# A change to a kernel

A Trainium2 kernel in Tile for eight cores. Each change is traced through the code before it is run; then its result is given, and at the end why.

## The inputs

From the reference program:

~~~python
kernel_name = 'mk_conv_preact_d2_conv_nchw256_cc35da'
~~~

The reference program's inputs, by name, type and shape, before any split over the cores:

~~~text
x: bfloat16 [8, 256, 64, 64]
L0_conv_w_qkv: bfloat16 [768, 256, 1, 1]
L0_conv_w_dw: bfloat16 [768, 1, 5, 5]
L0_conv_w_pw: bfloat16 [768, 8, 1, 1]
L0_conv_w_proj: bfloat16 [256, 512, 1, 1]
L1_conv_qkv_w: bfloat16 [768, 256]
L1_conv_out_w: bfloat16 [256, 256]
L1_conv_proj_lw: bfloat16 [64, 64]
L1_conv_proj_lb: bfloat16 [64]
~~~

## The kernel

This version passes the check below. Parts that the changes do not touch are left out, as marked.

~~~python
from contextlib import ExitStack
import concourse.bass as bass
import concourse.tile as tile
from concourse import mybir
from concourse.masks import make_identity
BF = mybir.dt.bfloat16
F32 = mybir.dt.float32
U32 = mybir.dt.uint32
AF = mybir.ActivationFunctionType
ALU = mybir.AluOpType
AX = mybir.AxisListType
PSUM = bass.MemoryType.PSUM
DRAM = bass.MemoryType.DRAM
class Evac:
    def __init__(self, nc, act_every=2):
        self.nc = nc
        self.load = [0.0, 0.0]
    def pick(self, cols):
        d = self.load[0] + cols / 0.96 + 130
        a = self.load[1] + cols / 1.2 + 200
        if d <= a:
            self.load[0] = d
            return 0
        self.load[1] = a
        return 1
    def add(self, eng, ns):
        self.load[eng] += ns
    def cols(self, ap):
        n = 1
        for s in ap.shape[1:]:
            n *= s
        return n
    def copy(self, out, in_):
        if self.pick(self.cols(in_)) == 0:
            self.nc.vector.tensor_copy(out, in_)
        else:
            self.nc.scalar.activation(out, in_, AF.Copy)
    def relu(self, out, in_):
        if self.pick(self.cols(in_)) == 0:
            self.nc.vector.tensor_scalar_max(out, in_, 0.0)
        else:
            self.nc.scalar.activation(out, in_, AF.Relu)
def bcast(ap, dims):
    return ap
def group_norm(nc, ev, pool, pspool, src, dst, gmat, tag):
    st = pool.tile([128, 2, 8, 6], F32, name=tag + "st")
    mv = pool.tile([128, 2, 2], F32, name=tag + "mv")
    for t in range(2):
        for k in range(8):
            nc.vector.bn_stats(st[:, t, k, :], src[:, t, k * 512:(k + 1) * 512])
        nc.vector.bn_aggr(mv[:, t, :], st[:, t, :, :].rearrange("p a b -> p (a b)"))
    return gn_finish(nc, pool, pspool, mv, gmat, tag)
def gn_finish(nc, pool, pspool, mv, gmat, tag, moments=None):
    s = moments
    if s is None:
        s = pool.tile([128, 2, 2], F32, name=tag + "s")
# ... lines 57 to 59 left out
    gp = pspool.tile([128, 512], F32, name=tag + "gp", tag="mm")
    nc.tensor.matmul(gp[:, 0:4], gmat[:], s[:].rearrange("p a b -> p (a b)"), start=True, stop=True)
    g = pool.tile([128, 2, 2], F32, name=tag + "g")
    nc.vector.tensor_copy(g[:].rearrange("p a b -> p (a b)"), gp[:, 0:4])
    sc = pool.tile([128, 2], F32, name=tag + "sc")
    bi = pool.tile([128, 2], F32, name=tag + "bi")
    var = pool.tile([128, 2], F32, name=tag + "var")
# ... lines 67 to 72 left out
def load_wT(nc, ev, pool, pspool, ident, src_rows, nrow_tiles, ncol_tiles, dst, tag):
    for t in range(nrow_tiles):
        w = pool.tile([128, ncol_tiles * 128], BF, name=tag + "w", tag="wload", bufs=3)
        for po, n, ap in src_rows(t):
            nc.sync.dma_start(out=w[po:po + n, :], in_=ap)
        pt = pspool.tile([128, 4, 128], BF, name=tag + "pt", tag="mm")
        for c in range(ncol_tiles):
            nc.tensor.transpose(pt[:, c, :], w[:, c * 128:(c + 1) * 128], ident[:])
        ev.copy(dst[:, 0:ncol_tiles, t * 128:(t + 1) * 128], pt[:, 0:ncol_tiles, :])
PITCH = 16
ROWS = 68
PH = PITCH * ROWS
QP = 4 * PH
def stage_l0(tc, nc, ev, ins, cst, x, x1, gst):
# ... lines 87 to 89 left out
    with (
        tc.tile_pool(name="l0w", bufs=1) as wp,
        tc.tile_pool(name="l0d", bufs=1, space=DRAM) as dp,
        tc.tile_pool(name="l0o", bufs=1) as op_,
    ):
        wqkvT = wp.tile([128, 2, 768], BF, name="wqkvT")
        wprojT = wp.tile([128, 4, 256], BF, name="wprojT")
        aggq = op_.tile([128, 8, 1024], BF, name="aggq")
        qr = op_.tile([128, 2, QP], BF, name="qr")
        a1 = op_.tile([128, 2, 256], BF, name="a1")
        irep8 = op_.tile([128, 128, 8], BF, name="irep8")
        nc.gpsimd.tensor_copy(irep8[:], ident[:].unsqueeze(2).to_broadcast([128, 128, 8]))
        with (
            tc.tile_pool(name="l0a", bufs=1) as ap_,
            ExitStack() as banks,
        ):
            ps = banks.enter_context(tc.tile_pool(name="l0ps", bufs=6, space=PSUM))
            pkv = banks.enter_context(tc.tile_pool(name="l0kv", bufs=1, space=PSUM))
            dwt = ap_.tile([128, 6, 25], BF, name="dwt")
            pwt = ap_.tile([128, 6, 8], BF, name="pwt")
# ... lines 110 to 115 left out
            wraw = ap_.tile([128, 6, 256], BF, name="wraw", tag="wraw", bufs=1)
# ... lines 117 to 120 left out
            wpraw = ap_.tile([128, 2, 512], BF, name="wpraw")
            nc.sync.dma_start(out=wpraw[:], in_=ins["L0_conv_w_proj"][:, :, 0, 0].rearrange("(t q) c -> q t c", q=128))
            for t in range(6):
                pt = ps.tile([128, 2, 128], BF, name="wpt", tag="mm")
# ... lines 125 to 142 left out
            mom = ap_.tile([128, 2, 2], F32, name="mom1")
            st = ap_.tile([128, 12, 6], F32, name="g1st")
            mv = ap_.tile([128, 2, 2], F32, name="g1mv")
            acc = ap_.tile([128, 2], F32, name="g1acc")
# ... lines 147 to 150 left out
            junk = ap_.tile([128, 2048], BF, name="g1junk", tag="akv", bufs=2)
# ... lines 152 to 161 left out
            xn = ap_.tile([128, 2, 4096], BF, name="xn")
# ... lines 163 to 166 left out
            pwx = ap_.tile([128, 6, 2, 8], BF, name="pwx")
            for hh in range(2):
                nc.vector.tensor_scalar(pwx[:, :, hh, :], pwt[:], cst["parity"][:, hh:hh + 1], None, op0=ALU.mult)
            dwrep = ap_.tile([128, 48, 25], BF, name="dwrep")
            pwrep = ap_.tile([128, 48, 16], BF, name="pwrep")
            irep = ap_.tile([128, 8, 8, 16], BF, name="irep", tag="ln", bufs=1)
            nc.vector.tensor_copy(irep[:], ident[:].rearrange("p (s c) -> p s c", c=16).unsqueeze(2).to_broadcast([128, 8, 8, 16]))
            pwr = ap_.tile([128, 6, 8, 16], BF, name="pwr")
            nc.vector.tensor_copy(pwr[:], pwx[:].rearrange("p t a b -> p t (a b)").unsqueeze(2).to_broadcast([128, 6, 8, 16]))
            for t in range(6):
                pa = ps.tile([128, 512], F32, name="pa", tag="mm")
# ... lines 178 to 185 left out
            dall = ap_.tile([128, 240, 4], BF, name="dall")
            dv = dwrep[:].rearrange("p s (y d) -> p (s y) d", d=5)
            for wm in range(4):
                eng = nc.vector if wm < 3 else nc.gpsimd
                for dx in range(5):
# ... lines 191 to 193 left out
                    elif wm == 3:
                        dtmp = ap_.tile([128, 240], BF, name="dtmp", tag="dtmp", bufs=1)
# ... lines 196 to 200 left out
            qstore = dp.tile([6, 128, QP], BF, name="qstore")
            kv1 = pkv.tile([128, 2, 129], F32, name="kv1")
            kv2 = pkv.tile([128, 2, 129], F32, name="kv2")
            order = [4, 2, 5, 3, 0, 1]
            kvbufs = [ap_.tile([128, 512 + 2], BF, name=f"k1_{i}") for i in range(4)]
# ... lines 206 to 208 left out
            akv = [ap_.tile([128, 8, 4, 257], BF, name=f"akv{i}", tag="akv", bufs=2) for i in range(2)]
            for b in akv:
                nc.gpsimd.memset(b[:, :, :, 256:257], 1.0)
            qpt = [ap_.tile([128, QP], BF, name=f"qp{i}") for i in range(2)]
            def zero_pads(q):
                v = q.rearrange("p (f h b) -> p f h b", f=4, b=PITCH)
                nc.gpsimd.memset(v[:, :, 0:2, :], 0.0)
                nc.gpsimd.memset(v[:, :, 66:68, :], 0.0)
            wins = {}
            cws = {}
            def proj_tile(idx):
# ... lines 220 to 224 left out
                for ch in range(8):
                    pp = ps.tile([128, 512], F32, name="pp", tag="mm")
# ... lines 227 to 230 left out
                win = ap_.tile([128, 8, PH], BF, name="win", tag="win", bufs=2)
                for j in range(8):
                    ph = (j - 2) % 4
                    sh = (j - 2) // 4
                    src = qstore[t].rearrange("(s c) f -> c s f", c=16)
                    eng = nc.sync if j % 2 == 0 else nc.gpsimd
                    eng.dma_start(out=win[j * 16:(j + 1) * 16, :, :], in_=src[:, :, ph * PH + sh: ph * PH + PH + sh])
                wz = win[:].rearrange("p s (h b) -> p s h b", b=PITCH)
# ... lines 239 to 241 left out
                cw = ap_.tile([128, 8, 20, 16], BF, name="cw", tag="cw", bufs=2)
# ... lines 243 to 247 left out
            def conv_kv(idx):
# ... lines 249 to 253 left out
                for m in range(8):
                    pc = ps.tile([128, 512], F32, name="pc", tag="mm")
                    for s in range(8):
# ... lines 257 to 263 left out
                        if s == 3:
                            yield
                    o = dst[:, m, :, (0 if isk else 128):(128 if isk else 256)].rearrange("p w (s o) -> p s w o", s=8)
                    i = pc[:].rearrange("p (s w o) -> p s w o", s=8, w=4)
                    (ev.relu if isk else ev.copy)(o, i)
                    yield
            def CONVW(win, s, r0):
                return win[:, s, r0 * 16:(r0 + 8) * 16]
            def kv2_acc(half):
                b = akv[half]
                for m in range(8):
                    for w in range(4):
                        nc.tensor.matmul(kv2[:, half, :], b[:, m, w, 0:128], b[:, m, w, 128:257],
                                         start=(m == 0 and w == 0 and half == 0), stop=(m == 7 and w == 3), skip_group_check=True)
            def conv_q(t, nh):
                win, cw = wins[t], cws[t]
                wv = win[:].rearrange("p s (h b) -> p s h b", b=PITCH)
                for pr in range(4):
                    pc = ps.tile([128, 512], F32, name="pq", tag="mm")
# ... lines 283 to 293 left out
            def kv1_tiles(lo, hi):
                for t in range(lo, hi):
                    pk = ps.tile([128, 512], F32, name="pk", tag="mm")
                    for c in range(2):
                        nc.tensor.matmul(pk[:], xn[:, c, t * 128:(t + 1) * 128], wqkvT[:, c, 256:768], start=(c == 0), stop=(c == 1))
                    b = kvbufs[t % 4]
                    ev.relu(b[:, 0:256], pk[:, 0:256])
                    ev.copy(b[:, 256:514].rearrange("p (a v) -> p a v", a=2)[:, :, 0:128], pk[:, 256:512].rearrange("p (a v) -> p a v", a=2))
                    for hf in range(2):
                        nc.tensor.matmul(kv1[:, hf, :], b[:, hf * 128:(hf + 1) * 128], b[:, 256 + hf * 129:256 + (hf + 1) * 129],
                                         start=(t == 0 and hf == 0), stop=(t == 31), skip_group_check=True)
            def fold(kv, hf, woff, tag, dst):
                m1 = ap_.tile([128, 128], BF, name=tag + "m", tag="m1", bufs=2)
                nc.vector.tensor_tensor(m1[:], kv[:, hf, 0:128], mask8[:], op=ALU.mult)
                yield
                pt = ps.tile([128, 128], BF, name=tag + "t", tag="mm")
                nc.tensor.transpose(pt[:], m1[:], ident[:])
                m1T = ap_.tile([128, 128], BF, name=tag + "mT", tag="m1T", bufs=2)
                nc.vector.tensor_copy(m1T[:], pt[:])
                yield
                pa = ps.tile([128, 256], F32, name=tag + "a", tag="mm")
                nc.tensor.matmul(pa[:], m1T[:], wprojT[:, woff + hf, :], start=True, stop=True)
                ev.copy(dst, pa[:])
            def scaled(q, pr, direct):
                if direct:
                    nc.vector.tensor_tensor(q, q, pr[:], op=ALU.mult)
                else:
                    rb = ap_.tile([128, 512], BF, name="rb", tag="rb", bufs=2)
                    nc.scalar.activation(rb[:], pr[:], AF.Copy)
                    nc.vector.tensor_tensor(q, q, rb[:], op=ALU.mult)
            def branch1():
                ksc = ap_.tile([128, 2, 32], BF, name="ksc")
# ... lines 326 to 334 left out
                for bk in range(2):
                    rc = ap_.tile([128, 512], BF, name="rc1", tag="rc2", bufs=2)
                    rcs.append(rc)
                    pd = ps.tile([128, 512], F32, name="pd1", tag="mm")
# ... lines 339 to 342 left out
                    ln = ap_.tile([128, 512], F32, name="ln1", tag="ln", bufs=1)
# ... lines 344 to 346 left out
                for j in range(8):
                    for hf in range(2):
                        pr = ps.tile([128, 512], F32, name="pr1", tag="mm")
# ... lines 350 to 355 left out
            def branch2_w():
                a2 = ap_.tile([128, 2, 256], BF, name="a2")
                ks2 = ap_.tile([128, 2], BF, name="ks2")
# ... lines 359 to 361 left out
                irep2 = ap_.tile([128, 4, 2, 4, 16], BF, name="irep2")
                for tt in range(4):
                    nc.gpsimd.tensor_copy(irep2[:, tt, :, :, :], ident[:, tt * 32:(tt + 1) * 32].rearrange("p (s o) -> p s o", s=2).unsqueeze(2).to_broadcast([128, 2, 4, 16]))
                a2r = ap_.tile([128, 8, 256], BF, name="a2r")
                pk = ps.tile([128, 8], F32, name="pk2", tag="mm")
                for t in range(0, 8, 2):
                    pa = ps.tile([128, 2, 256], F32, name="pa2", tag="mm")
# ... lines 369 to 376 left out
                kr = ap_.tile([128, 8], F32, name="kr")
                nc.vector.tensor_copy(kr[:], pk[:])
                yield
                ksc2 = ap_.tile([128, 8, 32], BF, name="ksc2")
# ... lines 381 to 387 left out
            def branch2_q(nh):
                pd = ps.tile([128, 512], F32, name="pd2", tag="mm")
# ... lines 390 to 392 left out
                ln = ap_.tile([128, 512], F32, name="ln2", tag="ln", bufs=1)
                rc = ap_.tile([128, 512], BF, name="rc2", tag="rc2", bufs=2)
# ... lines 395 to 397 left out
                for t in range(8):
                    pr = ps.tile([128, 512], F32, name="pr2", tag="mm")
# ... lines 400 to 404 left out
            def final():
                def xview(t, mt, ph, nh):
                    return t[:, mt, :].rearrange("p (h b f) -> p f h b", f=4, b=16)[:, ph, nh * 32:(nh + 1) * 32, :]
                def rows32(pj, nh, wi, step):
                    for t in range(8):
                        for s2 in range(2):
                            for wp in range(2):
                                mt = s2 ^ step
                                r = slice(s2 * 64 + wp * 32, s2 * 64 + wp * 32 + 32)
                                nc.tensor.matmul(pj[wp][mt][:], a2z[r, wp * 2 + wi, t, mt * 128:(mt + 1) * 128], aggq[r, t, nh * 512:(nh + 1) * 512],
                                                 start=(step == 0 and t == 0), stop=(t == 7), tile_position=(r.start, 0), skip_group_check=True)
                def first(nh, wi):
                    pj = [[ps.tile([128, 512], F32, name=f"pj{mt}", tag="mm") for mt in range(2)] for _ in range(2)]
                    rows32(pj, nh, wi, 0)
                    for wp in range(2):
                        for mt in range(2):
                            p = pj[wp][mt][:].rearrange("p (h b) -> p h b", b=16)
                            nc.vector.tensor_tensor(p, p, xview(x, mt, wp * 2 + wi, nh), op=ALU.add)
                    return pj
                def second_a(nh, wi, pj):
                    for wp in range(2):
                        j = (wp * 2 + wi) * 2 + nh
                        for mt in range(2):
                            for k in range(2):
                                nc.tensor.matmul(pj[wp][mt][:], a1[:, k, mt * 128:(mt + 1) * 128], q1s[:, k, j * 512:(j + 1) * 512], start=False, stop=False, skip_group_check=True)
                def second_b(nh, wi, pj):
                    rows32(pj, nh, wi, 1)
                    for wp in range(2):
                        for mt in range(2):
                            if (nh, wi) != (1, 1):
                                copy(nh, wi, pj, wp, mt)
                def copy(nh, wi, pj, wp, mt):
                    nc.scalar.activation(xview(x1, mt, wp * 2 + wi, nh), pj[wp][mt][:].rearrange("p (h b) -> p h b", b=16), AF.Copy)
                def stats(nh, wi, pj):
                    last = (nh, wi) == (1, 1)
                    pairs = [(0, 0), (0, 1), (1, 0), (1, 1)]
                    def src(wp, mt):
                        return pj[wp][mt][:].rearrange("p (h b) -> p h b", b=16) if last else xview(x1, mt, wp * 2 + wi, nh)
                    for k in range(4):
                        wp, mt = pairs[k]
                        nc.vector.tensor_reduce(gst["xbp"][:, mt, wp * 2 + wi, nh * 32:(nh + 1) * 32], src(wp, mt), axis=AX.X, op=ALU.add)
                        wp, mt = pairs[(k + 2) % 4] if last else pairs[k]
                        j = (wp * 2 + wi) * 2 + nh
                        junk = ap_.tile([128, 32, 16], BF, name="junk", tag="junk", bufs=1)
                        nc.scalar.activation(junk[:], src(wp, mt), AF.Square, accum_out=gst["sq"][:, mt, j:j + 1])
# ... lines 450 to 460 left out
                mom = pool.tile([128, 2, 2], F32, name="mom")
# ... lines 462 to 476 left out
            def run(*gens):
                main, *side = gens
                for _ in main:
                    for g in side:
                        next(g, None)
                for g in side:
                    for _ in g:
                        pass
# ... lines 485 to 488 left out
            w2raw = ap_.tile([128, 6, 256], BF, name="w2raw", tag="wraw", bufs=1)
            nc.scalar.dma_start(out=w2raw[:], in_=ins["L1_conv_qkv_w"][:, :].rearrange("(t q) c -> q t c", q=128))
            for t in range(6):
                pt = ps.tile([128, 2, 128], BF, name="wpt2", tag="mm")
# ... lines 493 to 500 left out
            for t in range(2):
                pt = ps.tile([128, 4, 128], BF, name="wppt", tag="mm")
# ... lines 503 to 505 left out
            q1s = ap_.tile([128, 2, 4096], BF, name="q1s", tag="akv", bufs=2)
            run(conv_kv(3), branch1())
            kv2_acc(1)
            a2z = ap_.tile([128, 4, 8, 256], BF, name="a2z", tag="akv", bufs=2)
            def q0():
                for nh in range(2):
                    yield from conv_q(0, nh)
# ... lines 513 to 517 left out
            ps = banks.enter_context(tc.tile_pool(name="l0ps2", bufs=8, space=PSUM))
            final()
def make_consts(tc, nc, pool):
    c = {}
    ident = pool.tile([128, 128], BF, name="ident")
    make_identity(nc, ident[:])
    c["ident"] = ident
    eps15 = pool.tile([128, 1], F32, name="eps15")
    nc.vector.memset(eps15[:], 1e-15)
    c["eps15"] = eps15
    m8 = pool.tile([128, 128], F32, name="mask8")
# ... lines 529 to 533 left out
    g = pool.tile([128, 128], F32, name="gmat")
    nc.vector.tensor_scalar(g[:], m8[:], 0.125, None, op0=ALU.mult)
    c["gmat"] = g
    par = pool.tile([128, 2], F32, name="parity")
# ... lines 538 to 540 left out
    tp = pool.tile([128, 4, 5], BF, name="toep")
# ... lines 542 to 545 left out
    wm = pool.tile([128, 4], F32, name="wmask")
# ... lines 547 to 554 left out
def stage_l1(tc, nc, ev, ins, cst, x1, emit_out, gst):
    ident, iota64 = cst["ident"], cst["iota64"]
    with tc.tile_pool(name="l1o", bufs=1) as op_:
        kT = op_.tile([128, 2, 64, 64], BF, name="kT")
        ixk = op_.tile([128, 4, 2, 3, 2], U16, name="ixk")
        vsg = op_.tile([128, 2, 64, 64], BF, name="vsg")
        qc = op_.tile([128, 2, 4096], BF, name="qc")
        cq = op_.tile([128, 2, 4096], BF, name="cq")
        kqF = op_.tile([128, 8320], BF, name="kq")
        kq = kqF[:].rearrange("p (a n e) -> p a n e", a=2, e=65)
        ohb = op_.tile([128, 2, 2, 64, 6], BF, name="ohb")
        nc.gpsimd.memset(ohb[:], 0.0)
        wo2T = op_.tile([128, 2, 256], BF, name="wo2T")
        w2lT = op_.tile([128, 4, 256], BF, name="w2lT")
        bout = op_.tile([128, 2], F32, name="bout")
        ones = op_.tile([128, 64], BF, name="ones")
        sbias = op_.tile([128, 1], F32, name="sbias")
        flag = op_.tile([1, 1], I32, name="flag")
        nc.gpsimd.memset(sbias[:], 0.0)
        nc.gpsimd.memset(ones[:], 1.0)
        kg = op_.tile([128, 2, 3, 16, 2, 64], BF, name="kg")
        def mm_chain():
            last = [False]
            def mm(*args, **kw):
                m = nc.tensor.matmul(*args, start=True, stop=True, **kw)
                if last[0]:
                    tc.keep_in_program_order(m)
                last[0] = True
            return mm
        def gather_k(g, i, ordered=False):
            hp, t3 = i // 3, i % 3
            ic = nc.gpsimd.indirect_copy(kg[:, hp, t3, :, :, :].rearrange("p n c k -> p (n c) k").bitcast(F32),
                                    kT[:, hp, :, :].bitcast(F32), ixk[:, g, hp, t3, :], i_know_this_is_slow=True)
            if ordered:
                tc.keep_in_program_order(ic)
        def gather_v(g, vg, i, pg):
            mm = mm_chain()
            h2, e0 = i // 16, i % 16 * 4
            for ee in range(4):
                for tp in range(2):
                    mm(pg[tp * 64:(tp + 1) * 64, ee * 96:(ee + 1) * 96].rearrange("p (a n t) -> p a n t", a=2, n=16), vsg[:, h2, e0 + ee, :],
                       ohb[:, h2, :, g * 16:(g + 1) * 16, tp::2])
            ev.copy(vg[h2][:].rearrange("p a n t e -> p e (a n t)")[:, e0:e0 + 4, :], pg[:, 0:384].rearrange("p (e x) -> p e x", e=4))
        def scores(g, hp, n2, st, start):
            for np_ in range(2):
                n = g * 16 + np_ * 8 + n2
                for t3 in range(3):
                    o = (np_ * 3 + t3) * 64
                    for h2 in range(2):
                        r = slice(h2 * 64, (h2 + 1) * 64)
                        nc.tensor.matmul(st[h2][:, o:o + 64], kg[r, hp, t3, np_ * 8 + n2, :, :].rearrange("p a k -> p (a k)"),
                                         qc[r, hp, n * 64:(n + 1) * 64], start=start, stop=True, skip_group_check=True)
        def scores_T(g, hp, n2, kg, p1):
            for h2 in range(2):
                for np_ in range(2):
                    n = g * 16 + np_ * 8 + n2
                    nc.tensor.matmul(p1[h2][np_ * 64:(np_ + 1) * 64, 0:384].rearrange("p (t k) -> p t k", t=3), qc[h2 * 64:(h2 + 1) * 64, hp, n * 64:(n + 1) * 64],
                                     kg[h2 * 64:(h2 + 1) * 64, hp, :, np_ * 8 + n2, :, :].rearrange("p t c k -> p t (c k)"), start=True, stop=True)
        with (
            tc.tile_pool(name="l1a", bufs=1) as ap_,
            tc.tile_pool(name="l1d", bufs=1, space=DRAM) as dp,
            tc.tile_pool(name="l1ps", bufs=7, space=PSUM) as ps,
        ):
            sc, bi, xb = gst["sc"], gst["bi"], gst["xb"]
            xn = ap_.tile([128, 2, 4096], BF, name="xn2")
            for ch in range(8):
                for t in range(2):
# ... lines 622 to 624 left out
                    elif (ch, t) in ((4, 1), (5, 1)):
                        nc.scalar.activation(xn[:, t, o], x1[:, t, o], AF.Identity, bias=bi[:, t:t + 1], scale=sc[:, t:t + 1])
                    else:
                        nc.vector.tensor_scalar(xn[:, t, o], x1[:, t, o], sc[:, t:t + 1], bi[:, t:t + 1], op0=ALU.mult, op1=ALU.add)
            comp = ap_.tile([128, 2, 2, 64], BF, name="comp")
            nc.gpsimd.memset(comp[:], 0.0)
            kvbF = ap_.tile([128, 8320], BF, name="kvbT")
# ... lines 632 to 636 left out
            w2f = ap_.tile([128, 2, 512], F32, name="w2f", tag="wtmp")
            nc.gpsimd.tensor_copy(w2f[:], w2T[:, :, 0:512])
            def topk():
                pq = ps.tile([128, 4, 64], F32, name="pqb", tag="mm")
# ... lines 641 to 644 left out
                qkb = ap_.tile([128, 4, 64], F32, name="qkb", tag="qkb")
                nc.vector.tensor_copy(qkb[:], pq[:])
                yield
                scr = ap_.tile([64, 2, 2, 64], F32, name="scr")
                for h2 in range(2):
                    pss = ps.tile([128, 512], F32, name="pss", tag="mm")
# ... lines 651 to 654 left out
                mx8 = ap_.tile([64, 4, 8], F32, name="mx8")
                ix8 = ap_.tile([64, 4, 8], U32, name="ix8")
# ... lines 657 to 661 left out
                ixf = ap_.tile([64, 4, 8], F32, name="ixf")
                nc.vector.tensor_copy(ixf[:], ix8[:])
                oh = ap_.tile([64, 2, 6, 2, 64], BF, name="oh")
# ... lines 665 to 668 left out
                rx = ap_.tile([64, 2, 12], BF, name="rx")
                for c in range(2):
                    nc.vector.tensor_copy(rx[:, c, :].rearrange("p (j t) -> p j t", j=4), ixf[:, :, c:6:2])
                pix = ps.tile([128, 8, 12], F32, name="pix", tag="mm")
# ... lines 673 to 682 left out
                pt = ps.tile([128, 2, 6, 64], BF, name="poh", tag="mm")
# ... lines 684 to 691 left out
                cs = ap_.tile([128, 2, 64], F32, name="cs", tag="qkb")
# ... lines 693 to 699 left out
            vd = dp.tile([128, 2, 64, 64], BF, name="vd")
            kacc = ap_.tile([128, 16], F32, name="kacc")
            kvd = dp.tile([128, 2, 64, 65], BF, name="kvd")
            selq = ap_.tile([128, 16, 32], BF, name="selq")
# ... lines 704 to 707 left out
            identf = ap_.tile([128, 128], F32, name="identf")
            nc.gpsimd.tensor_copy(identf[:], ident[:])
            red = ap_.tile([128, 2], F32, name="red")
            nc.gpsimd.memset(red[:], 0.0)
            selk = kg[:].rearrange("p a t n c k -> p (a t n c k)")[0:64, 0:2048].rearrange("p (c g k n d) -> p c g k n d", c=2, g=8, k=8, n=8)
            def selk_part(k):
                if k == 0:
                    nc.gpsimd.memset(selk, 0.0)
                for c in range(2):
                    nc.gpsimd.tensor_copy(selk[:, c, :, k, :, c], ident[0:64, 0:64].rearrange("p (a b) -> p a b", b=8))
            def load_kvb(lo):
                for hp in range(2):
                    kv_dma[0] = nc.sync.dma_start(out=kvbT[hp * 64 + lo:hp * 64 + lo + 16, :, :], in_=kvd[:, hp, lo:lo + 16, :].rearrange("p m e -> m p e"))
                    tc.keep_in_program_order(kv_dma[0])
            kv_dma = [None]
            def tok_gen(mq):
                cks, v1s = {}, {}
                for st in range(16 + 2):
                    tp = st
                    if tp < 16:
                        def proj(name, o):
                            p = ps.tile([128, 8, 64], F32, name=name, tag="mm")
                            for i in range(2):
                                for c in range(2):
                                    t = tp * 2 + i
                                    nc.tensor.matmul(p[:, i * 4:(i + 1) * 4, :].rearrange("p a b -> p (a b)"), xn[:, c, t * 128:(t + 1) * 128], w2T[:, c, o:o + 256], start=(c == 0), stop=(c == 1))
                            return p
                        p1 = proj("p1", 256)
                        ck = ap_.tile([128, 8, 64], BF, name="ck", tag="ck", bufs=4)
                        if mq is None:
                            nc.scalar.activation(ck[:], p1[:], AF.Exp)
                        else:
                            mx = ap_.tile([128, 2, 8], F32, name="mx", tag="mx", bufs=2)
                            nc.vector.tensor_reduce(mx[:, 0, :], p1[:], axis=AX.X, op=ALU.max)
                            ks = ap_.tile([128, 8, 64], F32, name="ks", tag="wtmp")
# ... lines 743 to 748 left out
                        if mq is None:
                            junk = ap_.tile([128, 512], BF, name="junk", tag="junk", bufs=2)
# ... lines 751 to 753 left out
                        z = ap_.tile([128, 2, 8], F32, name="z", tag="z", bufs=3)
                        nc.vector.tensor_reduce(z[:, 0, :], ck[:], axis=AX.X, op=ALU.add)
                        nc.vector.reciprocal(z[:, 1, :], z[:, 0, :])
                        v1 = ap_.tile([128, 8, 65], BF, name="v1", tag="v1", bufs=4)
# ... lines 758 to 762 left out
                    if tp >= 0:
                        pkb = [ps.tile([128, 512], F32, name=f"pkb{b}", tag="mm") for b in range(2)]
# ... lines 765 to 782 left out
            psq = ps.tile([128, 512], F32, name="psq", tag="psq", bufs=1)
            def q_proj(ch, hp):
                pq_ = ps.tile([128, 512], F32, name="pqc", tag="mm")
                for c in range(2):
                    nc.tensor.matmul(pq_[:], w2T[:, c, hp * 128:(hp + 1) * 128], xn[:, c, ch * 512:(ch + 1) * 512], start=(c == 0), stop=(c == 1), skip_group_check=True)
                return pq_
            sqs = []
            def sq_sum(j):
                nc.tensor.matmul(psq[0:32, :], selq[:, j, :], sqs[j][:], start=(j == 0), stop=(j == 15), skip_group_check=True)
            def square(x):
                sq = ap_.tile([128, 512], BF, name="sq", tag="sq", bufs=5)
                tc.keep_in_program_order(nc.gpsimd.tensor_tensor(sq[:], x, x, op=ALU.mult))
                sqs.append(sq)
                if len(sqs) > 3:
                    sq_sum(len(sqs) - 4)
            def v_gen():
                for ch in range(8):
                    for hp in range(2):
                        pv = ps.tile([128, 512], F32, name="pvc", tag="mm")
                        for c in range(2):
                            nc.tensor.matmul(pv[:], w2T[:, c, 512 + hp * 128:512 + (hp + 1) * 128], xn[:, c, ch * 512:(ch + 1) * 512], start=(c == 0), stop=(c == 1))
                        ev.copy(vt[:, hp, ch * 512:(ch + 1) * 512], pv[:])
                        if ch % 2 and hp:
                            ms = slice(ch * 8 - 8, ch * 8 + 8)
                            tc.keep_in_program_order(nc.sync.dma_start(out=vd[:, :, ms, :].rearrange("p a m k -> p a (m k)"), in_=vt[:, :, ms.start * 64:ms.stop * 64]))
# ... lines 808 to 811 left out
            def k_gen():
                for hp in range(2):
                    for ch in range(8):
                        pk = ps.tile([128, 512], F32, name="pkc", tag="mm")
                        for c in range(2):
                            nc.tensor.matmul(pk[:], w2T[:, c, 256 + hp * 128:256 + (hp + 1) * 128], xn[:, c, ch * 512:(ch + 1) * 512], start=(c == 0), stop=(c == 1))
                        kv = kT[:, hp, ch * 8:(ch + 1) * 8, :].rearrange("p m k -> p (m k)")
                        ev.copy(kv, pk[:])
                        yield
# ... lines 821 to 835 left out
            for i in range(36):
                for gen, n, first, last in ((tg, 18, 0, 30), (qg, 17, 6, 36), (kgn, 16, 8, 36), (vg, 16, 4, 30), (tk, 9, 5, 20)):
                    for _ in range((max(min(i + 1, last) - first, 0) * n) // (last - first) - (max(min(i, last) - first, 0) * n) // (last - first)):
                        next(gen, None)
                if i < 8:
# ... lines 841 to 848 left out
            prd = ps.tile([128, 2, 128], F32, name="prd", tag="mm")
            for a in range(2):
                nc.tensor.matmul(prd[0:1, a, :], red[:, a:a + 1], identf[:], start=True, stop=True)
            rmx = ap_.tile([1, 2], F32, name="rmx")
            nc.vector.tensor_reduce(rmx[:], prd[0:1, :, :], axis=AX.X, op=ALU.max)
            unsafe = ap_.tile([1, 1], F32, name="unsafe")
            nc.vector.tensor_tensor(unsafe[:], rmx[:, 0:1], rmx[:, 1:2], op=ALU.mult)
            lim = ap_.tile([1, 2], F32, name="lim")
# ... lines 857 to 862 left out
            def comp_gen():
                for e0 in range(0, 65, 4):
                    ne = min(4, 65 - e0)
                    pcs = ps.tile([128, 4, 2, 64], F32, name="pcs", tag="mm")
                    for e in range(e0, e0 + ne):
                        for h2 in range(2):
                            nc.tensor.matmul(pcs[h2 * 64:(h2 + 1) * 64, e - e0, :, :], kvbT[:, h2 * 64:(h2 + 1) * 64, e], comp[:, h2, :, :], start=True, stop=True)
                    if e0 < 64:
                        ev.copy(kq[:, :, :, e0:e0 + 4].rearrange("p a n e -> p (a n) e"), pcs[:].rearrange("p e a n -> p (a n) e"))
                    else:
                        nc.vector.tensor_scalar(kq[:, :, :, 64], pcs[:, 0, :, :], 1e-6, None, op0=ALU.add)
                    yield
            last_dma = kv_dma[0].ins
            def out_weights():
                woT = ap_.tile([128, 4, 256], BF, name="woT")
                wor = ap_.tile([128, 2, 4, 64], BF, name="wor")
                nc.sync.dma_start(out=wor[:], in_=ins["L1_conv_out_w"][:, :].rearrange("(t q) (h e) -> q t h e", q=128, e=64))
                wod = ap_.tile([128, 2, 4, 2, 64], BF, name="wod")
                for u in range(2):
                    nc.gpsimd.tensor_copy(wod[:, :, :, u, :], wor[:])
                for t in range(2):
                    pt = ps.tile([128, 4, 128], BF, name="wopt", tag="mm")
# ... lines 885 to 887 left out
                    pt2 = ps.tile([128, 2, 128], BF, name="wopt2", tag="mm")
# ... lines 889 to 891 left out
                pl = ap_.tile([64, 2, 64], BF, name="pl")
                for u in range(2):
                    nc.sync.dma_start(out=pl[:, u, :], in_=ins["L1_conv_proj_lw"][:, :])
                lb = ap_.tile([64, 1], BF, name="lb")
                nc.sync.dma_start(out=lb[:], in_=ins["L1_conv_proj_lb"][:].unsqueeze(1))
                for h2 in range(2):
                    pw = ps.tile([128, 512], F32, name="pw2", tag="mm")
                    nc.tensor.matmul(pw[:], pl[:].rearrange("p a b -> p (a b)"), woT[0:64, h2 * 2:h2 * 2 + 2, :].rearrange("p a b -> p (a b)"), start=True, stop=True)
                    nc.scalar.copy(w2lT[:, h2 * 2:h2 * 2 + 2, :], pw[:].rearrange("p (a b) -> p a b", a=2))
                pb = ps.tile([128, 512], F32, name="pb2", tag="mm")
# ... lines 902 to 910 left out
            with tc.If(rv != 0):
                mq = ap_.tile([128, 128], BF, name="mq")
                mqT = ap_.tile([128, 128], BF, name="mqT")
                for _ in tok_gen(mq):
                    pass
                ptm = ps.tile([128, 128], BF, name="ptm", tag="mm")
# ... lines 917 to 928 left out
                osf = ap_.tile([128, 2, 2, 512], BF, name="osf", tag="osf", bufs=1)
                for g in (3, 2, 1, 0):
                    for i in range(6):
                        gather_k(g, i)
                    for i in range(32):
                        gather_v(g, vgf, i, ps.tile([128, 512], F32, name="pvf", tag="mm"))
                    for hp in range(2):
                        mxs = ap_.tile([128, 2, 64], F32, name="mxs", tag="mxs", bufs=1)
                        nc.gpsimd.memset(mxs[:], 0.0)
                        for n2 in range(8):
                            p1 = [ps.tile([128, 512], F32, name=f"p1m{h2}", tag="mm") for h2 in range(2)]
# ... lines 940 to 942 left out
                        mxb = ap_.tile([128, 128], BF, name="mxb", tag="mxb", bufs=1)
                        nc.vector.tensor_scalar(mxb[:], mxs[:].rearrange("p a b -> p (a b)"), -1.0, None, op0=ALU.mult)
                        pm = ps.tile([128, 128], BF, name="pm", tag="mm")
                        nc.tensor.transpose(pm[:], mxb[:], ident[:])
                        nm = ap_.tile([128, 128], BF, name="nm", tag="nm", bufs=1)
                        nc.vector.tensor_copy(nm[:], pm[:])
                        for n2 in range(8):
                            sf = [ps.tile([128, 512], F32, name=f"sf{h2}", tag="mm") for h2 in range(2)]
                            pf = [ap_.tile([128, 6, 64], BF, name=f"pf{h2}", tag="v1", bufs=4) for h2 in range(2)]
# ... lines 952 to 958 left out
                            od = [ps.tile([128, 512], F32, name=f"odf{k}", tag="mm") for k in range(2)]
# ... lines 960 to 965 left out
                            rf = ap_.tile([128, 128], F32, name="rf", tag="rf", bufs=1)
                            nc.vector.reciprocal(rf[:], od[0][:, 0:128])
                            nc.vector.tensor_tensor(osf[:, hp, :, n2 * 64:(n2 + 1) * 64], od[1][:, 0:128].rearrange("p (a q) -> p a q", a=2), rf[:].rearrange("p (a q) -> p a q", a=2), op=ALU.mult)
                    for mt in range(2):
                        for np_ in range(2):
                            fx = ps.tile([128, 512], F32, name="fx", tag="mm")
# ... lines 972 to 974 left out
                            nc.vector.tensor_tensor(xs, xs, fx[:], op=ALU.add)
                for lo in range(0, 64, 16):
                    load_kvb(lo)
                for _ in comp_gen():
                    pass
                nc.gpsimd.memset(qc[:], 0.0)
                nc.gpsimd.memset(sbias[:], -200.0)
        with (
            tc.tile_pool(name="l1m", bufs=1) as mp,
            tc.tile_pool(name="l1mps", bufs=8, space=PSUM) as ps,
        ):
            def T1(name):
                return ps.tile([128, 512], F32, name=name, tag="t")
            vgt, ptt, osb, olb, rbt = {}, {}, {}, {}, {}
            def gv(g, i):
                if i % 16 == 0:
                    vgt.setdefault(g, []).append(mp.tile([128, 2, 16, 3, 64], BF, name="vg", tag="vg", bufs=3))
                gather_v(g, vgt[g], i, T1("pgv"))
            def score(g, hp, n2):
                if n2 == 0:
                    ptt[g, hp] = [mp.tile([128, 6, 8, 64], BF, name=f"pT{h2}", tag="pT", bufs=4) for h2 in range(2)]
                st = [T1(f"st{h2}") for h2 in range(2)]
                scores(g, hp, n2, st, True)
                for h2 in range(2):
                    nc.scalar.activation(ptt[g, hp][h2][:, :, n2, :], st[h2][:, 0:384].rearrange("p (a q) -> p a q", a=6), AF.Exp, scale=0.125)
                    ev.add(1, 380)
            def score_half(g, hp, np_, pair):
                if np_ == 0 and pair == 0:
                    ptt[g, hp] = [mp.tile([128, 6, 8, 64], BF, name=f"pT{h2}", tag="pT", bufs=4) for h2 in range(2)]
                st = [T1(f"st{h2}") for h2 in range(2)]
                for k in range(2):
                    n2 = pair * 2 + k
                    n = g * 16 + np_ * 8 + n2
                    for t3 in range(3):
                        o = (k * 3 + t3) * 64
                        for h2 in range(2):
                            r = slice(h2 * 64, (h2 + 1) * 64)
                            nc.tensor.matmul(st[h2][:, o:o + 64], kg[r, hp, t3, np_ * 8 + n2, :, :].rearrange("p a k -> p (a k)"),
                                             qc[r, hp, n * 64:(n + 1) * 64], start=True, stop=True, skip_group_check=True)
                for h2 in range(2):
                    nc.scalar.activation(ptt[g, hp][h2][:, np_ * 3:(np_ + 1) * 3, pair * 2:pair * 2 + 2, :], st[h2][:, 0:384].rearrange("p (k t q) -> p t k q", k=2, t=3), AF.Exp, scale=0.125)
                    ev.add(1, 380)
            def recip(key, den):
                rb = mp.tile([128, 512], F32, name="rb", tag="rb", bufs=2)
                nc.scalar.activation(rb[:], den[:], AF.Ln)
                nc.scalar.activation(rb[:], rb[:], AF.Exp, scale=-1.0, bias=sbias[:] if key[0] == "s" else 0.0)
                ev.add(1, 980)
                rbt[key] = rb
            ckt = {}
            def weigh(g, hp):
                if hp:
                    ck = gst["w2T"][:].rearrange("p a b -> p (a b)")[:, 0:1024].rearrange("p (n q) -> p n q", q=64)
                else:
                    ck = gst["xbp"][:].rearrange("p a b c -> p (a b c)").bitcast(BF).rearrange("p (n q) -> p n q", q=64)
                nc.gpsimd.tensor_tensor(ck, cq[:, hp, g * 1024:(g + 1) * 1024].rearrange("p (n q) -> p n q", q=64),
                                        kq[:, hp, g * 16:(g + 1) * 16, 64:65].to_broadcast([128, 16, 64]), op=ALU.mult)
                ckt[g, hp] = ck
            def lin_den(g, hp):
                if hp == 0:
                    olb[g] = mp.tile([128, 4, 512], BF, name="olb", tag="olb", bufs=1)
                ck = ckt[g, hp]
                lab = [T1(f"lad{h2}") for h2 in range(2)]
                for np_ in range(2):
                    for h2 in range(2):
                        rr = slice(h2 * 64, (h2 + 1) * 64)
                        r = slice(np_ * 64, (np_ + 1) * 64)
                        nc.tensor.matmul(lab[h2][r, :], ones[rr, :], ck[rr, np_ * 8:(np_ + 1) * 8, :].rearrange("p n q -> p (n q)"), start=True, stop=True)
                for h2 in range(2):
                    recip(("l", g, hp, h2), lab[h2])
            def lin_num(g, hp):
                lab = [T1(f"lab{h2}") for h2 in range(2)]
                for n2 in range(8):
                    for h2 in range(2):
                        rr = slice(h2 * 64, (h2 + 1) * 64)
                        for np_ in range(2):
                            n = g * 16 + np_ * 8 + n2
                            r = slice(np_ * 64, (np_ + 1) * 64)
                            nc.tensor.matmul(lab[h2][r, n2 * 64:(n2 + 1) * 64], kq[rr, hp, n, 0:64], cq[rr, hp, n * 64:(n + 1) * 64], start=True, stop=True)
                for h2 in range(2):
                    nc.vector.tensor_tensor(olb[g][:, hp * 2 + h2, :], lab[h2][:], rbt["l", g, hp, h2][:], op=ALU.mult)
                    ev.add(0, 600)
            def av_den(g, hp, np_):
                oab = T1("oad")
                for t3 in range(3):
                    for h2 in range(2):
                        nc.tensor.matmul(oab[h2 * 64:(h2 + 1) * 64, :], ones[:], ptt[g, hp][h2][:, np_ * 3 + t3, :, :].rearrange("p n q -> p (n q)"), start=(t3 == 0), stop=(t3 == 2))
                recip(("s", g, hp, np_), oab)
            def av_num(g, hp, np_):
                if (hp, np_) == (0, 0):
                    osb[g] = mp.tile([128, 2, 2, 512], BF, name="osb", tag="osb", bufs=1)
                oab = T1("oab")
                for n2 in range(8):
                    for t3 in range(3):
                        for h2 in range(2):
                            nc.tensor.matmul(oab[h2 * 64:(h2 + 1) * 64, n2 * 64:(n2 + 1) * 64], vgt[g][h2][:, hp, np_ * 8 + n2, t3, :],
                                             ptt[g, hp][h2][:, np_ * 3 + t3, n2, :], start=(t3 == 0), stop=(t3 == 2))
                nc.vector.tensor_tensor(osb[g][:, hp, np_, :], oab[:], rbt["s", g, hp, np_][:], op=ALU.mult)
                ev.add(0, 600)
            fts = {}
            def outp_lin(g, mt, nps):
                f = fts[g, mt] = {a: T1(f"f{a}") for a in nps}
                for h in range(4):
                    for np_ in nps:
                        r = slice(np_ * 64, (np_ + 1) * 64)
                        nc.tensor.matmul(f[np_][:], w2lT[r, h, mt * 128:(mt + 1) * 128], olb[g][r, h, :], start=(h == 0), stop=False)
            def outp(g, mt, nps, emit=None, lin=True):
                n0 = g * 16
                if lin:
                    outp_lin(g, mt, nps)
                f = fts[g, mt]
                for np_ in nps:
                    for hp in range(2):
                        nc.tensor.matmul(f[np_][:], wo2T[:, hp, mt * 128:(mt + 1) * 128], osb[g][:, hp, np_, :], start=False, stop=(hp == 1))
                    xs = x1[:, mt, (n0 + np_ * 8) * 64:(n0 + np_ * 8 + 8) * 64]
                    nc.vector.scalar_tensor_tensor(xs, f[np_][:], bout[:, mt:mt + 1], xs, op0=ALU.add, op1=ALU.add)
                    ev.add(0, 660)
                if emit:
                    emit_out(g, emit, x1, mp, {"kg": kg, "kT": kT, "vs": vsg, "qc": qc, "cq": cq})
            ev.load = [0.0, 0.0]
            for hp in range(2):
                weigh(0, hp)
            for g in range(3):
                for i in range(16):
                    score(g, i // 8, i % 8)
                    for k in range(2) if g == 0 else range(1):
                        gv(g, 2 * i + k if g == 0 else 16 + i)
                    if g > 0 and i in (1, 3):
                        outp(g - 1, i // 2, (0, 1), (0, 1) if i == 3 else None)
                    if i in (5, 9):
                        lin_den(g, i // 9)
                    if i in (8, 12):
                        lin_num(g, i // 12)
# ... lines 1107 to 1109 left out
                av = [lambda: av_den(g, 0, 0), lambda: av_den(g, 1, 0), lambda: av_num(g, 0, 0), lambda: av_num(g, 1, 0),
                      lambda: av_den(g, 0, 1), lambda: av_den(g, 1, 1), lambda: av_num(g, 0, 1), lambda: av_num(g, 1, 1)]
                for i, f in enumerate(av):
                    f()
                    for k in range(2):
                        gv(g + 1, 2 * i + k)
                    if i < 2:
                        weigh(g + 1, i)
                    if g == 2 and i == 3:
                        for mt in range(2):
                            outp(2, mt, (0,), (0,) if mt else None)
            g = 3
            for i in range(16):
                score_half(g, i // 4 % 2, i // 8, i % 4)
                if i < 8:
                    for k in range(2):
                        gv(g, 16 + 2 * i + k)
                if i in (0, 2):
                    outp(2, i // 2, (1,), (1,) if i == 2 else None)
                if i in (3, 5):
                    lin_den(g, i // 5)
                if i in (4, 7):
                    lin_num(g, i // 7)
                if i == 8:
                    for hp in range(2):
                        av_den(g, hp, 0)
                if i == 9:
                    for hp in range(2):
                        av_num(g, hp, 0)
                    for mt in range(2):
                        outp_lin(g, mt, (0,))
                if i == 10:
                    for mt in range(2):
                        outp(g, mt, (0,), (0,) if mt else None, lin=False)
            for hp in range(2):
                av_den(g, hp, 1)
            for hp in range(2):
                av_num(g, hp, 1)
            for mt in range(2):
                outp(g, mt, (1,), (1,) if mt else None)
def more_consts(tc, nc, pool, c):
    io = pool.tile([128, 64], F32, name="iota64")
    nc.gpsimd.iota(io[:], pattern=[[1, 64]], base=0, channel_multiplier=0, allow_small_or_imprecise_dtypes=True)
    c["iota64"] = io
def input_shard_spec():
    return {"x": (("core_a", "core_b", "hbm"), None, None, None)}
def kernel(tc, ins, outs):
    nc = tc.nc
    out = outs[0]
    with tc.tile_pool(name="c", bufs=1) as cp, tc.tile_pool(name="od", bufs=1, space=DRAM) as dp:
# ... lines 1160 to 1163 left out
        gst = {"pool": cp, "xb": cp.tile([128, 2, 64], F32, name="xb"), "w2T": cp.tile([128, 2, 768], BF, name="w2T"), "sq": cp.tile([128, 2, 8], F32, name="g2sq"), "xbp": cp.tile([128, 2, 4, 64], F32, name="xbp")}
        x1 = cp.tile([128, 2, 4096], BF, name="x1")
        stage_l0(tc, nc, ev, ins, cst, x1, x1, gst)
        def flat(t, lo, n):
            v = t[:]
            if len(v.shape) == 4:
                v = v.rearrange("p a b c -> p (a b c)")
            elif len(v.shape) == 5:
                v = v.rearrange("p a b c d -> p (a b c d)")
            elif len(v.shape) == 6:
                v = v.rearrange("p a b c d e -> p (a b c d e)")
            else:
                v = v.rearrange("p a b -> p (a b)")
            return v[:, lo:lo + 8 * n].rearrange("p (r f) -> p r f", r=8)
        def emit_out(g, nps, y, mp, dead):
            def halves(t, mt, np_):
                return [(mt, np_, h * 256, 256, flat(t, h * 4096, 256)) for h in range(2)]
            def ed():
                return dp.tile([8, 128, 512], BF, name="ed", tag="ed", bufs=6)[:]
            if g == 0:
                calls = [[(mt, a, 0, 512, ed()) for mt, a in ((0, 0), (0, 1), (1, 0), (1, 1))]]
            elif g == 1:
                calls = [[(0, 0, 0, 512, ed())] + halves(dead["qc"], 0, 1) + halves(dead["cq"], 1, 0) + [(1, 1, 0, 512, ed())]]
            elif g == 2 and nps[0] == 0:
                calls = [halves(dead["qc"], 0, 0) + halves(dead["cq"], 1, 0)]
            elif g == 2:
                calls = [[(mt, 1, 0, 512, flat(dead["kT"], mt * 4096, 512)) for mt in range(2)]]
            elif nps[0] == 0:
                calls = [[(mt, 0, 0, 512, flat(dead["vs"], mt * 4096, 512)) for mt in range(2)]]
            else:
                calls = [[(mt, 1, 0, 512, flat(dead["kg"], mt * 4096, 512)) for mt in range(2)]]
            for pieces in calls:
                with tc.collective(replica_groups=[list(range(8))], shared_outs=[p[4] for p in pieces], sems=len(pieces)) as cc:
                    for c, (mt, a, lo, n, dst) in enumerate(pieces):
                        o = g * 1024 + a * 512 + lo
                        sb = dst.shape[0] == 128
                        cc.remote_dma_broadcast_einops(dst, y[:, mt, o:o + n], remote_sem=cc.sems[c], repeat="R p f -> S p R f" if sb else "R p f -> S R p f")
                    for c, p in enumerate(pieces):
                        cc.wait_inc(cc.sems[c], 16, acquire=[p[4]])
                for mt, a, lo, n, dst in pieces:
                    o = g * 1024 + a * 512 + lo
                    od = out[:, mt * 128:(mt + 1) * 128, :, :].rearrange("r p h w -> p r (h w)" if dst.shape[0] == 128 else "r p h w -> r p (h w)")
                    nc.sync.dma_start(out=od[:, :, o:o + n], in_=dst)
        stage_l1(tc, nc, ev, ins, cst, x1, emit_out, gst)
~~~

## The check

Each version is built for the chip and then run in the instruction-level simulator with its race detector on. The run must end, and the outputs must be finite and agree with the reference within bounds. A version can fail by a data race, a semaphore race, a deadlock, NaN or inf, wrong values, a read of memory that it has not written, or a refusal by the build. The simulator fills memory that was never written with NaN and refuses most reads of bytes that still belong to an earlier tile. Tile gives a tile its slot at its first write; tiles of one tag take their slots in the order in which the code first writes them, while other ready work may be reordered; a deadlock over slots is found when the kernel is built.

## Change 1, to the kernel above

~~~diff
--- before.py
+++ after.py
@@ -1096,28 +1096,32 @@
             for g in range(3):
                 for i in range(16):
                     score(g, i // 8, i % 8)
-                    for k in range(2) if g == 0 else range(1):
-                        gv(g, 2 * i + k if g == 0 else 16 + i)
+                    lo = 16 if g else 0
+                    for k in range(lo + min(i, 11) * (32 - lo) // 11, lo + min(i + 1, 11) * (32 - lo) // 11):
+                        gv(g, k)
                     if g > 0 and i in (1, 3):
                         outp(g - 1, i // 2, (0, 1), (0, 1) if i == 3 else None)
-                    if i in (5, 9):
-                        lin_den(g, i // 9)
-                    if i in (8, 12):
-                        lin_num(g, i // 12)
+                    if i == 4:
+                        lin_den(g, 0)
+                    if i == 7:
+                        lin_num(g, 0)
+                        weigh(g + 1, 0)
+                    if i in (9, 12):
+                        av_den(g, 0, i // 12)
+                    if i in (11, 14):
+                        av_num(g, 0, i // 14)
                     if i in (7, 15):
                         for k in range(3):
                             gather_k(g + 1, i // 8 * 3 + k)
-                av = [lambda: av_den(g, 0, 0), lambda: av_den(g, 1, 0), lambda: av_num(g, 0, 0), lambda: av_num(g, 1, 0),
-                      lambda: av_den(g, 0, 1), lambda: av_den(g, 1, 1), lambda: av_num(g, 0, 1), lambda: av_num(g, 1, 1)]
+                av = [lambda: av_den(g, 1, 0), lambda: av_den(g, 1, 1), lambda: av_num(g, 1, 0), lambda: av_num(g, 1, 1), lambda: lin_den(g, 1), lambda: lin_num(g, 1)]
                 for i, f in enumerate(av):
+                    for k in range(i * 16 // 6, (i + 1) * 16 // 6):
+                        gv(g + 1, k)
                     f()
-                    for k in range(2):
-                        gv(g + 1, 2 * i + k)
-                    if i < 2:
-                        weigh(g + 1, i)
-                    if g == 2 and i == 3:
-                        for mt in range(2):
-                            outp(2, mt, (0,), (0,) if mt else None)
+                weigh(g + 1, 1)
+                if g == 2:
+                    for mt in range(2):
+                        outp(2, mt, (0,), (0,) if mt else None)
             g = 3
             for i in range(16):
                 score_half(g, i // 4 % 2, i // 8, i % 4)
~~~

### Trace

1. The hunks, in diff order.
- The `gv` loop in the score phase becomes `range(lo + min(i, 11) * (32 - lo) // 11, ...)`. It touches `vg` (3 slots) and `T1` banks (tag "t", 8).
- `lin_den(g, 0)` moves to i=4 and `lin_num(g, 0)` to i=7. `weigh(g + 1, 0)` joins i=7. These touch `rb` (2 slots), `olb` (1), and the `xbp` bytes.
- `av_den(g, 0, np_)` moves to i=9, 12 and `av_num(g, 0, np_)` to i=11, 14. These touch `pT` (4), `osb` (1), `rb` and `vg`.
- `av` shrinks to six calls: the hp=1 attention pieces, then `lin_den(g, 1)` and `lin_num(g, 1)`. `gv(g + 1, k)` now goes before each call.
- `weigh(g + 1, 1)` comes after the list (`w2T` bytes). `outp(2, mt, (0,), ...)` also moves after it.

2. Does the `gv` range cover every index once?
For g=0, lo=0: i=0 gives 0..1 (1·32//11=2), i=1 gives 2..4, i=5 gives 14..16 (160//11=14, 192//11=17), and i=10 gives 29..31. From i=11 both ends are 32 and the range is empty.
For g=1 and 2, lo=16: i=0 gives 16 (16+16//11=17), i=10 gives 30 and 31 (16+160//11=30).
In the `av` loop, i·16//6 runs 0, 2, 5, 8, 10, 13, 16, so 0..15 are each covered once.
g=3 keeps `gv(g, 16 + 2 * i + k)` for 16..31. Each group gets 32, ascending, so `if i % 16 == 0: vgt.setdefault(g, []).append(...)` appends twice, and `vg[h2]` with `h2 = i // 16` exists when used.

3. Does `av_num(g, 0, 0)` at i=11 read `vgt` before it is written?
It reads `vgt[g][h2][:, hp, np_ * 8 + n2, t3, :]` for both h2 and all e. The last `gv` is at i=10, and at i=11 the empty `gv` loop stands before the call. All 64 e columns are written earlier in program order, so Tile's read-after-write dependency covers them.

4. Can the three `vg` slots jam?
First writes run vg0a, vg0b, vg1a (in `av` of g=0, `gv(1, 0)`), vg1b (g=1, i=0), vg2a (`av` of g=1), vg2b (g=2, i=0), vg3a, vg3b.
vg1a takes the third, unused slot. vg1b needs vg0a, whose last reader is `av_num(0, 1, 1)`, fourth in the g=0 list and earlier in the code. vg2a needs vg0b, with the same last reader.
vg2b needs vg1a, last read by `av_num(1, 1, 1)`, also earlier. vg3a uses vg1b's slot, equally released. The new position of `gv(g + 1, ...)` before `f()` does not ask for a slot still owed to that list.

5. Is `pT` complete at i=9, and does its reuse work?
`av_den(g, 0, 0)` reads `ptt[g, 0][h2][:, np_*3+t3, :, :]`, all eight n2. `score(g, i // 8, i % 8)` writes n2=0..7 of hp=0 at i=0..7, so the tile is whole.
hp=1 gets its two slots at i=8, for four in total. `ptt[g+1, 0]` is first written in the next group, after the last hp=0 reader at i=14. `ptt[g+1, 1]` comes at the next i=8, after the `av` list. For g=3, `score_half` takes its hp=0 pair at i=0 and hp=1 pair at i=4, after those same readers. No slot is wanted by an instruction on which its own release depends.

6. `rb` has two slots: is any third reciprocal taken while two are still to be read?
i=4 makes ("l",g,0,0) and ("l",g,0,1), and `lin_num` at i=7 reads both. i=9 makes ("s",g,0,0), read at i=11. i=12 makes ("s",g,0,1), read at i=14.
In the list, two from `av_den(g, 1, 0)` and `(g, 1, 1)` are both read by the two `av_num` calls, then two from `lin_den(g, 1)` are read by `lin_num(g, 1)`. The peak is two. Every key read has been stored: `rbt["s", g, hp, np_]` and `rbt["l", g, hp, h2]`.

7. `olb` and `osb`, one slot each.
`olb[g]` is created at i=4 and first written by `lin_num(g, 0)` at i=7. The prior group's readers are `outp(g - 1, ...)` at i=1 and 3.
`osb[g]` is created and first written at i=11, again after i=3. On the change to g=3, `outp(2, ..., (1,))` at i=0, 2 precedes `lin_num` at i=4 and `av_num` at i=9. Both recycle forward.

8. Does the earlier `weigh(g + 1, 0)` overwrite a `ck` still needed?
hp=0 always uses `gst["xbp"]`. Its group-g reader is `lin_den(g, 0)` at i=4, and the overwrite is at i=7. The write on GpSimd waits on the TensorE reads through the tile dependency.
hp=1 uses `w2T`. Its reader `lin_den(g, 1)` is fifth in the list, and `weigh(g + 1, 1)` follows the list. The dictionary entry `ckt[g, 1]` is therefore the group-g one when read. For g=3, `weigh(3, 0)` runs at g=2, i=7 and `weigh(3, 1)` after that list, ahead of `lin_den` at i=3 and 5. Operands are SBUF only, legal for GpSimd, which the Trainium skill (PSUM) bars from PSUM.

9. Is `cq` or `qc` destroyed early by the output buffers?
`emit_out(1, ...)` at g=2, i=3 uses `flat(t, h * 4096, 256)`, columns 0..2047 of each half, which is n=0..31, groups 0 and 1. `lin_num(1, 1)` ended the `av` list of g=1 before it. Later `weigh(3, 0)` reads columns 3072..4095, and `lin_num(2, *)` reads 2048..3071. Both lie outside.
`emit_out(2, (0,))` reuses columns already used by group 1's receive, and its position only moves later. `kT` is received into at g=3, i=2, after `gather_k(3, ...)` at g=2, i=7 and 15. The order of the collectives among themselves is the same on every core.

10. `outp(2, mt, (0,))` after the list: are its inputs ready?
`outp_lin` reads `olb[2][r, h, :]` for h=0..3; h=2, 3 come from `lin_num(2, 1)`, the last list entry. `osb[2][:, hp, 0, :]` comes from i=11 and `av_num(2, 1, 0)`. All are written before.
`outp(2, ..., (1,))` later reads `osb[2][:, hp, 1, :]`, written at i=14 and by `av_num(2, 1, 1)`.

11. PSUM.
Does any new neighbour share a bank across engines or row tiles? Each call takes its own `T1`, one 2 KiB bank, and the Trainium skill (PSUM) has collisions per bank and quadrant. `lad0` and `lad1` keep the two row halves in separate banks, and `f[np_]` does the same. At most two or three tiles are open per call, each closed by a reader in the same call, so eight banks cannot be held against a later allocation. The only accumulation across calls, `outp_lin` followed by `outp(..., lin=False)`, is in g=3 and untouched.

12. `kg` reuse.
`gather_k(g + 1, 0..2)` at i=7 overwrites hp=0 after `score(g, 0, 7)`, and hp=1 at i=15 after `score(g, 1, 7)`. The added `weigh` ahead of it on GpSimd needs `kq`, `cq` and the end of `lin_den(g, 0)`. None of these waits on the gather, so no cycle appears.

13. Weighing. Counts, keys, slots and overwritten bytes all agree. The riskiest new access is the overwrite of `xbp` by `weigh(g + 1, 0)` at i=7; it is closed by `if i == 4: lin_den(g, 0)`, its last reader, standing earlier in the code. Left-out lines 1107 to 1109 lie in the `g` loop just after the old `lin_num` and are shown in the diff context as the `gather_k` loop. The forecast is a pass, with some remaining risk in the builder's scheduling.

Verdict before the run: it passes the check (chance of passing: 91 in 100).

### Result

The version passed the check.

## Why change 1 passed

A near version read memory that it had not written, or went out of bounds:

~~~text
concourse.bass_interp.WorkerFailure: Worker process crashed during simulation: 1 (exit code 1), 2 (exit code 1), 3 (exit code 1), 4 (exit code 1), 5 (exit code 1), 6 (exit code 1), 7 (exit code 1), 8 (exit code 1)
Worker 1 raised RuntimeError: Attempt to read data for sbuf tensor vg_11240 (id: 561) accessed memory that's potentially conflicting with
- v1_4105 (line 757, id: 230)
(The other workers' errors are in this exception's `raised`, and on stderr.)
~~~

From that version to this one:

~~~diff
--- before.py
+++ after.py
@@ -1097,6 +1097,7 @@
                 for i in range(16):
                     score(g, i // 8, i % 8)
-                    for k in range(2) if g == 0 else range(1):
-                        gv(g, 2 * i + k if g == 0 else 16 + i)
+                    lo = 16 if g else 0
+                    for k in range(lo + min(i, 11) * (32 - lo) // 11, lo + min(i + 1, 11) * (32 - lo) // 11):
+                        gv(g, k)
                     if g > 0 and i in (1, 3):
                         outp(g - 1, i // 2, (0, 1), (0, 1) if i == 3 else None)
~~~

The easiest place to break is `av_num(g, 0, 0)`, which now runs at i=11 inside the score loop. It reads `vgt[g][h2][:, hp, np_ * 8 + n2, t3, :]`, all 64 e columns of both halves. Each `gv` fills only four columns of one half (`i // 16, i % 16 * 4`), so calls 0 to 31 must all come earlier in the code. Tile orders a read only after writes that precede it in the code.

The new upper bound `lo + min(i + 1, 11) * (32 - lo) // 11` reaches 32 at i=10, and the loop stands ahead of `av_num` in the body.

The near version differs only in that loop. It kept `2 * i + k` for g=0, so by i=11 only calls 0 to 23 had been written, and half 1 held columns 0 to 31 of 64. Its message reports a read of `vg_11240` over bytes of `v1_4105`, a tile of the earlier `l1a` pool. The message names no instruction; the reader is likely `av_num(0, 0, 0)`. For g=1 and 2 the old loop would have reached only call 27 by i=11 (not run).

In the original kernel every `av_num` for g<3 followed the whole sixteen-trip loop, which protected it there. The rule that most reads of an unwritten or foreign byte are refused comes from the check and the message.

On a chip. No chip run of this version is shown, and a pass in the simulator leaves that open.

The trace in hindsight. Step 3 decided it, with step 2's recount: calls 0 to 31 end at i=10, and the reader comes at i=11. The recounted ranges, slot orders and `rb` keys agree with the code.

Step 13 misranks the danger with "The riskiest new access is the overwrite of `xbp`". The near run failed on a read of `vg`, most likely the one at i=11, which step 3 had already closed. 

The result settles, for the simulator, step 13's open doubt about the builder's scheduling. Steps 8 and 9 on moved overwrites and step 11 on banks met no complaint there either. Step 13 placed left-out lines through the diff context, which does print the `gather_k` loop.

To carry over. When a consumer moves into the loop that fills its tile, count the producer calls issued before it on that trip against everything it reads, for the first group and the later ones separately.
